# A change to a kernel

A Trainium2 kernel in Tile for eight cores. Each change is traced through the code before it is run; then its result is given, and at the end why.

## The inputs

From the reference program:

~~~python
kernel_name = 'mk_perceiver_d1_seqx_r4_7905e2'
~~~

The reference program's inputs, by name, type and shape, before any split over the cores:

~~~text
x: bfloat16 [2, 256, 256]
ctx_1024: bfloat16 [2, 4096, 256]
L0_xattn_Wq: bfloat16 [256, 256]
L0_xattn_bq: bfloat16 [256]
L0_xattn_Wk: bfloat16 [256, 256]
L0_xattn_bk: bfloat16 [256]
L0_xattn_Wv: bfloat16 [256, 256]
L0_xattn_bv: bfloat16 [256]
L0_xattn_Wo: bfloat16 [256, 256]
L0_xattn_bo: bfloat16 [256]
L0_attn_W_kv: bfloat16 [256, 64]
L0_attn_g_kv: bfloat16 [64]
L0_attn_W_kdec: bfloat16 [64, 256]
L0_attn_W_vdec: bfloat16 [64, 256]
L0_attn_W_q: bfloat16 [256, 128]
L0_attn_W_qdec: bfloat16 [128, 256]
L0_attn_W_krope: bfloat16 [256, 512]
L0_attn_W_qrope: bfloat16 [128, 512]
L0_attn_W_o: bfloat16 [256, 256]
L0_ffn_router_W: bfloat16 [256, 8]
L0_ffn_router_b: bfloat16 [8]
L0_ffn_W1: bfloat16 [8, 256, 1024]
L0_ffn_b1: bfloat16 [8, 1024]
L0_ffn_W2: bfloat16 [8, 1024, 256]
L0_ffn_b2: bfloat16 [8, 256]
~~~

## The kernel

This version passes the check below. Lines that stand in the diff are not repeated here, as marked.

~~~python
# ... lines 1 to 6 stand in the diff
OP = mybir.AluOpType
AX = mybir.AxisListType
G8 = [list(range(8))]
def input_shard_spec():
    return {
        "x": ("core_a", None, None),
        "ctx_1024": ("core_a", None, None),
    }
def bc(ap, dim, n):
    shp = list(ap.shape)
# ... lines 17 to 130 stand in the diff
    nc.sync.dma_start(rw[:], W("ffn_router_W")[:, :].rearrange("(k p) n -> p k n", p=128))
    rb = sb([64, 8], BF, "rb")
    nc.sync.dma_start(rb[:], bc(W("ffn_router_b")[:].rearrange("(a c) -> a c", a=1), 0, 64))
    b1 = sb([8, 1024], BF, "b1")
    nc.sync.dma_start(b1[:], W("ffn_b1")[:, :])
    b2 = sb([8, 256], BF, "b2")
    nc.sync.dma_start(b2[:], W("ffn_b2")[:, :])
    w1 = sb([128, 8, 2, 1024], BF, "w1")
    w2 = sb([128, 8, 8, 256], BF, "w2")
    for e in range(8):
# ... lines 141 to 300 stand in the diff
        for kk in range(k):
            dv = d[:, kk, :].rearrange("p (h t f) -> p h t f", t=2, f=16)
            sv = s_[:, kk, :].rearrange("p (h t f) -> p h t f", t=2, f=16)
# ... lines 304 to 338 stand in the diff
    rs = sb([64, 4], F32, "rs")
    xh1 = sb([64, 256], BF, "xh1")
    ln(xh1[:], x1[:], st[:, 0, :], mv[:, 0, :], lv[:, 0:1], rs[:, 0:1])
    ps = aux([128, 2, 64], BF)
    for c in range(2):
        nc.tensor.transpose(ps[:, c, :], xh1[:, c * 128:(c + 1) * 128], ident[0:64, 0:64])
    x1T = sb([128, 2, 64], BF, "x1T")
    vcopy(x1T[:], ps[:])
# ... lines 347 to 353 stand in the diff
                nc.tensor.matmul(rp[:, v, m, :], w[:, c, m * 128:(m + 1) * 128], x1T[:, c, :], start=(c == 0), stop=(c == 1))
    junk = sb([64, 64], F32, "junk")
    ssq = sb([64, 1], F32, "ssq")
    nc.scalar.activation(junk[:], kvp[:], AF.Square, accum_out=ssq[:])
    nc.scalar.activation(lv[:, 1:2], ssq[:], AF.Ln, scale=1.0 / 64, bias=epsT[0:64, 1:2])
    nc.scalar.activation(rs[:, 1:2], lv[:, 1:2], AF.Exp, scale=-0.5)
    cbar = sb([64, 64], BF, "cbar")
    nc.vector.scalar_tensor_tensor(cbar[:], kvp[:], rs[:, 1:2], gkv[:], OP.mult, OP.mult)
# ... lines 362 to 369 stand in the diff
    ps = aux([64, 64], BF)
    nc.tensor.transpose(ps[:], cbar[:], ident[0:64, 0:64])
    cT = sb([64, 64], BF, "cT")
    acopy(cT[:], ps[:])
    krA = sb([128, 8, 256], BF, "krA")
    cTA = sb([64, 8, 64], BF, "cTA")
    with tc.collective(replica_groups=G8, shared_outs=[krA[:], cTA[:]], sems=2) as cc:
        n = cc.remote_dma_broadcast_einops(krA[:], kr[:].rearrange("p m t -> p (m t)"), remote_sem=cc.sems[0], repeat="R p f -> S p R f")
        n2 = cc.remote_dma_broadcast_einops(cTA[:], cT[:], remote_sem=cc.sems[1], repeat="R p f -> S p R f")
        cc.wait_inc(cc.sems[0], n, acquire=[krA[:]])
        cc.wait_inc(cc.sems[1], n2, acquire=[cTA[:]])
    ps = aux([128, 64], F32)
    for c in range(2):
# ... lines 383 to 389 stand in the diff
    qr = sb([128, 4, 64], BF, "qr")
# ... lines 391 to 397 stand in the diff
    qc2 = sb([128, 2, 64], BF, "qc2")
# ... lines 399 to 405 stand in the diff
    cTB = sb([64, 256], BF, "cTB")
    acopy(cTB[:].rearrange("p (r t) -> p r t", t=64), cTA[:, bass.ds(b4, 4), :])
    ps = aux([128, 2, 256], F32)
    for m in range(2):
        nc.tensor.matmul(ps[:, m, :], w_kdec[:, m * 128:(m + 1) * 128], cTB[:], start=True, stop=True)
    kcB = sb([128, 2, 256], BF, "kcB")
    vcopy(kcB[:], ps[:])
    V2 = sb([128, 2, 16, 17], BF, "V2")
    nc.gpsimd.memset(V2[:, :, :, 16:17], 1.0)
    ps = aux([128, 2, 256], F32)
    for kt in range(2):
        nc.tensor.matmul(ps[:, kt, :], cTB[:, kt * 128:(kt + 1) * 128], w_vdec[:], start=True, stop=True)
    acopy(V2[:, :, :, 0:16], ps[:].rearrange("p k (h d) -> p k h d", d=16))
# ... lines 419 to 455 stand in the diff
    for c in range(2):
        nc.tensor.transpose(ps[:, c, :], xh2[:, c * 128:(c + 1) * 128], identf[0:64, 0:64])
    x2Tf = sb([128, 2, 64], F32, "x2Tf")
    vcopy(x2Tf[:], ps[:])
    x2T = sb([128, 2, 64], BF, "x2T")
    acopy(x2T[:], ps[:])
    ps = aux([64, 8], F32)
    for c in range(2):
        nc.tensor.matmul(ps[:], x2Tf[:, c, :], rwf[:, c, :], start=(c == 0), stop=(c == 1))
    lg = sb([64, 8], F32, "lg")
    nc.vector.tensor_tensor(lg[:], ps[:], rb[:], OP.add)
    mx8 = sb([64, 8], F32, "mx8")
    nc.vector.max(mx8[:], lg[:])
    ix8 = sb([64, 8], mybir.dt.uint32, "ix8")
    nc.vector.max_index(ix8[:], mx8[:], lg[:])
    ixf = sb([64, 1], F32, "ixf")
    vcopy(ixf[:], ix8[:, 0:1])
    oh = sb([64, 8], BF, "oh")
    nc.vector.tensor_scalar(oh[:], iota8[:], ixf[:, 0:1], None, OP.is_equal)
    nmx = sb([64, 1], F32, "nmx")
    nc.vector.tensor_scalar(nmx[:], mx8[:, 0:1], -1.0, None, OP.mult)
    ee = sb([64, 8], F32, "ee")
    es_ = sb([64, 1], F32, "es_")
    nc.scalar.activation(ee[:], lg[:], AF.Exp, bias=nmx[:, 0:1], accum_out=es_[:])
    gate = sb([64, 1], F32, "gate")
# ... lines 481 to 488 stand in the diff
    acopy(OHB[:], ps[:])
    ps = aux([8, 64], BF)
    nc.tensor.transpose(ps[:], oh[:], ident[0:64, 0:64])
    ohT = sb([8, 64], BF, "ohT")
    vcopy(ohT[:], ps[:])
    xg = sb([128, 2, 8, 64], BF, "xg")
    for c in range(2):
        nc.vector.tensor_tensor(xg[:, c], bc(x2T[:, c:c + 1, :], 1, 8), OHB[:], OP.mult)
    hT = sb([128, 8, 64], BF, "hT")
    for hb in range(2):
        ps = aux([128, 4, 64], F32)
        for cc_ in range(4):
            f = hb * 4 + cc_
            nc.tensor.matmul(ps[:, cc_, :], b1[:, f * 128:(f + 1) * 128], ohT[:], start=True, stop=False)
            for e in range(8):
                for c in range(2):
# ... lines 505 to 511 stand in the diff
        nc.vector.tensor_tensor(hm[:, f], bc(hT[:, f:f + 1, :], 1, 8), OHB[:], OP.mult)
        for e in range(8):
            for d in range(2):
                nc.tensor.matmul(yps[d][:], w2[:, e, f, d * 128:(d + 1) * 128], hm[:, f, e, :], start=False, stop=(f == 7 and e == 7))
    yT = sb([128, 2, 64], F32, "yT")
    vcopy(yT[:, 0], yps[0][:])
    acopy(yT[:, 1], yps[1][:])
    ps = aux([64, 256], F32)
    for d in range(2):
        nc.tensor.transpose(ps[:, d * 128:(d + 1) * 128], yT[:, d], identf[:])
    y = sb([64, 256], BF, "y")
    nc.vector.scalar_tensor_tensor(y[:], ps[:], gate[:, 0:1], x2[:], OP.mult, OP.add)
    yA = sb([64, 8, 256], BF, "yA")
    with tc.collective(replica_groups=G8, shared_outs=[yA[:]], sems=1) as cc:
        n = cc.remote_dma_broadcast_einops(yA[:], y[:], remote_sem=cc.sems[0], repeat="R p f -> S p R f")
        cc.wait_inc(cc.sems[0], n, acquire=[yA[:]])
    nc.sync.dma_start(out[:, :, :].rearrange("b (j p) c -> p (b j) c", p=64), yA[:])
~~~

## The check

Each version is built for the chip and then run in the instruction-level simulator with its race detector on. The run must end, and the outputs must be finite and agree with the reference within bounds. A version can fail by a data race, a semaphore race, a deadlock, NaN or inf, wrong values, a read of memory that it has not written, or a refusal by the build. The simulator fills memory that was never written with NaN and refuses most reads of bytes that still belong to an earlier tile. Tile gives a tile its slot at its first write; tiles of one tag take their slots in the order in which the code first writes them, while other ready work may be reordered; a deadlock over slots is found when the kernel is built.

## Change 1, to the kernel above

~~~diff
--- before.py
+++ after.py
@@ -1,6 +1,7 @@
 import numpy as np
 import concourse.bass as bass
 from concourse import mybir
+I32 = mybir.dt.int32
 F32 = mybir.dt.float32
 BF = mybir.dt.bfloat16
 AF = mybir.ActivationFunctionType
@@ -17,114 +18,103 @@
     shp[dim] = n
     return ap.broadcast_to(shp)
 def _tables():
-    t = {}
-    t["ident"] = np.eye(128, dtype=np.float32)
-    hm = np.zeros((128, 2), np.float32)
-    for p in range(128):
-        hm[p, (p % 32) // 16] = 1.0
-    t["hmask"] = hm
     inv = 1.0 / 10000.0 ** (np.arange(0, 32, 2, dtype=np.float32) / 32)
     pos = np.arange(256, dtype=np.float32)
     fr = np.outer(pos, inv).astype(np.float32)
     cos, sin = np.cos(fr), np.sin(fr)
-    cs = np.zeros((4, 128, 2, 64), np.float32)
+    t = np.zeros((4, 128, 4, 64), np.float32)
     for j in range(4):
         for p in range(128):
-            cs[j, p, 0] = cos[j * 64:j * 64 + 64, p % 16]
-            cs[j, p, 1] = sin[j * 64:j * 64 + 64, p % 16]
-    t["cs"] = cs
-    rm = np.zeros((128, 4), np.float32)
-    cm = np.zeros((128, 8), np.float32)
-    for p in range(128):
-        rm[p, p // 32] = 1.0
-        cm[p, p // 16] = 1.0
-    t["rmask"] = rm
-    t["cmask"] = cm
-    cz = np.zeros((4, 128, 2, 64), np.float32)
-    for j in range(4):
+            t[j, p, 0] = cos[j * 64:j * 64 + 64, p % 16]
+            t[j, p, 1] = sin[j * 64:j * 64 + 64, p % 16]
         for kt in range(2):
             k = kt * 128 + np.arange(128)[:, None]
             q = j * 64 + np.arange(64)[None, :]
-            cz[j, :, kt, :] = (k <= q)
-    t["causal"] = cz
-    t["iota8"] = np.tile(np.arange(8, dtype=np.float32), (64, 1))
+            t[j, :, 2 + kt, :] = (k <= q)
     return t
+LIMIT = 75.0
 def kernel(tc, ins, outs):
     from contextlib import ExitStack
     with ExitStack() as es:
         _body(tc, ins, outs[0], es)
 def _body(tc, ins, out, es):
+    from contextlib import ExitStack
     nc = tc.nc
     x_d, ctx_d = ins["x"], ins["ctx_1024"]
     W = lambda n: ins["L0_" + n]
     pool = es.enter_context(tc.sbuf_pool(name="sb", bufs=1))
-    pp = es.enter_context(tc.sbuf_pool(name="pp", bufs=3))
-    psS = es.enter_context(tc.psum_pool(name="psS", bufs=2))
-    psA = es.enter_context(tc.psum_pool(name="psA", bufs=2))
-    psX = es.enter_context(tc.psum_pool(name="psX", bufs=2))
+    loop = es.enter_context(ExitStack())
+    pp = loop.enter_context(tc.sbuf_pool(name="pp", bufs=8))
+    psS = loop.enter_context(tc.psum_pool(name="psS", bufs=2))
+    psA = loop.enter_context(tc.psum_pool(name="psA", bufs=1))
+    psX = loop.enter_context(tc.psum_pool(name="psX", bufs=1))
+    auxpool = [psX]
     def sb(shape, dt, name):
         return pool.tile(shape, dt, name=name)
     def aux(shape, dt):
-        return psX.tile(shape, dt, name="aux", tag="aux")
-    T = {k: nc.inline_tensor(v, name="tb_" + k) for k, v in _tables().items()}
-    nc.scalar.preload_act_table_set("natural_log_exp_and_others")
+        return auxpool[0].tile(shape, dt, name="aux", tag="aux")
+    vcopy = nc.vector.tensor_copy
+    acopy = nc.scalar.copy
+    tab = nc.inline_tensor(_tables(), name="tb_tab")
     pid_s = nc.sync.partition_id()
-    pid = nc.partition_id()
     j_s = pid_s % 4
-    b4 = (pid // 4) * 4
-    ident = sb([128, 128], BF, "ident")
-    nc.gpsimd.dma_start(ident[:], T["ident"][:, :])
     x_sb = sb([128, 2, 256], BF, "x_sb")
     nc.scalar.dma_start(x_sb[:], x_d[0].rearrange("(t p) c -> p t c", p=128))
     wraw = {}
-    for n, eng in (("Wk", nc.sync), ("Wq", nc.scalar)):
+    def wld(n, eng):
         wraw[n] = sb([128, 2, 256], BF, "raw" + n)
         eng.dma_start(wraw[n][:], W("xattn_" + n)[:, :].rearrange("(o p) c -> p o c", p=128))
+    wld("Wk", nc.scalar)
+    wld("Wq", nc.scalar)
     ctx_sb = sb([128, 8, 256], BF, "ctx_sb")
-    ctx_own = ctx_d[0, bass.ds(j_s * 1024, 1024), :]
-    for h in range(2):
-        nc.sync.dma_start(ctx_sb[:, 4 * h:4 * h + 4, :],
-                          ctx_d[0, bass.ds(j_s * 1024 + 512 * h, 512), :].rearrange("(t p) c -> p t c", p=128))
-    hmask = sb([128, 2], F32, "hmask")
-    nc.scalar.dma_start(hmask[:], T["hmask"][:, :])
-    braw = sb([128, 4], BF, "braw")
+    for (a, n) in ((0, 2), (2, 2), (4, 4)):
+        nc.sync.dma_start(ctx_sb[:, a:a + n, :],
+                          ctx_d[0, bass.ds(j_s * 1024 + 128 * a, 128 * n), :].rearrange("(t p) c -> p t c", p=128))
+    braw = sb([128, 6], BF, "braw")
     with nc.allow_non_contiguous_dma(reason="bias columns"):
         nc.scalar.dma_start(braw[:, 0:2], W("xattn_bq")[:].rearrange("(c p) -> p c", p=128), allow_slow_non_contiguous=True)
         nc.scalar.dma_start(braw[:, 2:4], W("xattn_bk")[:].rearrange("(c p) -> p c", p=128), allow_slow_non_contiguous=True)
-    for n, eng in (("Wv", nc.sync), ("Wo", nc.sync)):
-        wraw[n] = sb([128, 2, 256], BF, "raw" + n)
-        eng.dma_start(wraw[n][:], W("xattn_" + n)[:, :].rearrange("(o p) c -> p o c", p=128))
-    bvb = sb([128, 256], BF, "bvb")
-    nc.sync.dma_start(bvb[:], bc(W("xattn_bv")[:].rearrange("(a c) -> a c", a=1), 0, 128))
+    nc.scalar.preload_act_table_set("natural_log_exp_and_others")
+    wld("Wv", nc.sync)
+    wld("Wo", nc.sync)
+    with nc.allow_non_contiguous_dma(reason="bias columns"):
+        nc.sync.dma_start(braw[:, 4:6], W("xattn_bv")[:].rearrange("(c p) -> p c", p=128), allow_slow_non_contiguous=True)
+    pid = nc.partition_id()
+    b4 = (pid // 4) * 4
+    ident = sb([128, 128], BF, "ident")
+    nc.gpsimd.memset(ident[:], 0.0)
+    nc.gpsimd.affine_select(out=ident[:], in_=ident[:], compare_op=OP.not_equal, fill=1.0, base=0,
+                            pattern=[[-1, 128]], channel_multiplier=1)
+    epsT = sb([128, 2], F32, "epsT")
+    nc.gpsimd.memset(epsT[:, 0:1], 1e-5)
+    nc.gpsimd.memset(epsT[:, 1:2], 1e-6)
+    hmask = sb([128, 2], F32, "hmask")
+    nc.vector.tensor_reduce(hmask[:], ident[:].rearrange("p (g h f) -> p h g f", h=2, f=16), AX.XY, OP.add)
+    bcol = sb([128, 8], F32, "bcol")
+    nc.vector.tensor_copy(bcol[:, 0:4], braw[:, 0:4])
+    for hf in range(2):
+        nc.vector.tensor_tensor(bcol[:, 4 + 2 * hf:6 + 2 * hf], bc(bcol[:, hf:hf + 1], 1, 2), hmask[:], OP.mult)
     x_own = sb([64, 256], BF, "x_own")
     nc.sync.dma_start(x_own[:], x_d[0, bass.ds(j_s * 64, 64), :])
-    bob = sb([64, 256], BF, "bob")
-    nc.sync.dma_start(bob[:], bc(W("xattn_bo")[:].rearrange("(a c) -> a c", a=1), 0, 64))
-    cs_t = sb([128, 2, 64], F32, "cs_t")
-    nc.sync.dma_start(cs_t[:], T["cs"][bass.ds(j_s, 1)].rearrange("a p k t -> (a p) k t"))
-    causal_f = sb([128, 2, 64], F32, "causal_f")
-    nc.sync.dma_start(causal_f[:], T["causal"][bass.ds(j_s, 1)].rearrange("a p k t -> (a p) k t"))
-    rmask_f = sb([128, 12], F32, "rmask_f")
-    nc.sync.dma_start(rmask_f[:, 0:4], T["rmask"][:, :])
-    nc.sync.dma_start(rmask_f[:, 4:12], T["cmask"][:, :])
-    iota8 = sb([64, 8], F32, "iota8")
-    nc.sync.dma_start(iota8[:], T["iota8"][:, :])
-    identf = sb([128, 128], F32, "identf")
-    nc.sync.dma_start(identf[:], T["ident"][:, :])
-    def wload(name, k, n, shp=None):
+    tab_t = sb([128, 4, 64], F32, "tab_t")
+    nc.sync.dma_start(tab_t[:], tab[bass.ds(j_s, 1)].rearrange("a p k t -> (a p) k t"))
+    cs_t = tab_t[:, 0:2, :]
+    def wload(name, k, n):
         t = sb([128, k, n], BF, "w_" + name)
         nc.sync.dma_start(t[:], W("attn_" + name)[:, :].rearrange("(k p) n -> p k n", p=128))
         return t
     w_kv = wload("W_kv", 2, 64)
     w_q = wload("W_q", 2, 128)
-    w_qdec = wload("W_qdec", 1, 256)
     w_krope = wload("W_krope", 2, 512)
     w_qrope = wload("W_qrope", 1, 512)
+    w_qdec = wload("W_qdec", 1, 256)
     w_o = wload("W_o", 2, 256)
     w_kdec = sb([64, 256], BF, "w_kdec")
     nc.sync.dma_start(w_kdec[:], W("attn_W_kdec")[:, :])
     w_vdec = sb([64, 256], BF, "w_vdec")
     nc.sync.dma_start(w_vdec[:], W("attn_W_vdec")[:, :])
+    bob = sb([64, 256], BF, "bob")
+    nc.sync.dma_start(bob[:], bc(W("xattn_bo")[:].rearrange("(a c) -> a c", a=1), 0, 64))
     gkv = sb([64, 64], BF, "gkv")
     nc.sync.dma_start(gkv[:], bc(W("attn_g_kv")[:].rearrange("(a c) -> a c", a=1), 0, 64))
     rw = sb([128, 2, 8], BF, "rw")
@@ -141,160 +131,182 @@
         nc.sync.dma_start(w1[:, e], W("ffn_W1")[e].rearrange("(k p) f -> p k f", p=128))
     for e in range(8):
         nc.sync.dma_start(w2[:, e], W("ffn_W2")[e].rearrange("(c p) d -> p c d", p=128))
-    bcol = sb([128, 8], F32, "bcol")
-    nc.vector.tensor_copy(bcol[:, 0:4], braw[:])
-    for hf in range(2):
-        for hh in range(2):
-            nc.vector.tensor_tensor(bcol[:, 4 + 2 * hf + hh:5 + 2 * hf + hh], bcol[:, hf:hf + 1], hmask[:, hh:hh + 1], OP.mult)
-    def ln(dst, src, st, mv, lnv, rs, eps=1e-5):
+    def ln(dst, src, st, mv, lnv, rs):
         nc.vector.bn_stats(st, src)
         nc.vector.bn_aggr(mv, st)
         nc.scalar.activation(lnv, mv[:, 1:2], AF.Ln, bias=epsT[:mv.shape[0], 0:1])
         nc.scalar.activation(rs, lnv, AF.Exp, scale=-0.5)
         nc.vector.tensor_scalar(dst, src, mv[:, 0:1], rs, OP.subtract, OP.mult)
-    epsT = sb([128, 2], F32, "epsT")
-    nc.gpsimd.memset(epsT[:, 0:1], 1e-5)
-    nc.gpsimd.memset(epsT[:, 1:2], 1e-6)
-    def wT(n, ev):
-        ps = aux([128, 2, 256], BF)
+    def tr4(ps, raw):
         for o in range(2):
             for i in range(2):
-                nc.tensor.transpose(ps[:, i, o * 128:(o + 1) * 128], wraw[n][:, o, i * 128:(i + 1) * 128], ident[:])
-        t = sb([128, 2, 256], BF, "T" + n)
-        ev(t[:], ps[:])
-        return t
-    vcopy = nc.vector.tensor_copy
-    acopy = nc.scalar.copy
-    wkT = wT("Wk", vcopy)
+                nc.tensor.transpose(ps[:, i, o * 128:(o + 1) * 128], raw[:, o, i * 128:(i + 1) * 128], ident[:])
+    sA = psS.tile([128, 3, 1024], BF, name="S", tag="S")
+    bankA = lambda i: sA[:, i, 0:512].rearrange("p (a b) -> p a b", a=2)
+    wkT = sb([128, 2, 256], BF, "wkT")
+    wqT = sb([128, 2, 256], BF, "wqT")
     xh = sb([128, 2, 256], BF, "xh")
     st0 = sb([128, 2, 6], F32, "st0")
     mv0 = sb([128, 2, 2], F32, "mv0")
     lv0 = sb([128, 2], F32, "lv0")
     rs0 = sb([128, 2], F32, "rs0")
-    for t in range(2):
-        nc.vector.bn_stats(st0[:, t, :], x_sb[:, t, :])
-        nc.vector.bn_aggr(mv0[:, t, :], st0[:, t, :])
-    nc.scalar.activation(lv0[:], mv0[:, :, 1], AF.Ln, bias=epsT[:, 0:1])
-    nc.scalar.activation(rs0[:], lv0[:], AF.Exp, scale=-0.5)
-    for t in range(2):
-        nc.vector.tensor_scalar(xh[:, t, :], x_sb[:, t, :], mv0[:, t, 0:1], rs0[:, t:t + 1], OP.subtract, OP.mult)
-    wqT = wT("Wq", acopy)
     xhT = sb([128, 2, 256], BF, "xhT")
-    ps = aux([128, 2, 256], BF)
-    for c in range(2):
-        for t in range(2):
-            nc.tensor.transpose(ps[:, c, t * 128:(t + 1) * 128], xh[:, t, c * 128:(c + 1) * 128], ident[:])
-    vcopy(xhT[:], ps[:])
     ctxT = sb([128, 2, 1024], BF, "ctxT")
     KT = sb([128, 2, 1024], BF, "KT")
     Vx = sb([128, 8, 16, 17], BF, "Vx")
     nc.gpsimd.memset(Vx[:, :, :, 16:17], 1.0)
     Qbd = sb([128, 2, 2, 256], BF, "Qbd")
-    def do_ctxT(h, ev):
-        ps = aux([128, 2, 512], BF)
+    for t in range(2):
+        nc.vector.bn_stats(st0[:, t, :], x_sb[:, t, :])
+        nc.vector.bn_aggr(mv0[:, t, :], st0[:, t, :])
+    tr4(bankA(0), wraw["Wk"])
+    nc.scalar.activation(lv0[:], mv0[:, :, 1], AF.Ln, bias=epsT[:, 0:1])
+    nc.scalar.activation(rs0[:], lv0[:], AF.Exp, scale=-0.5)
+    vcopy(wkT[:], bankA(0))
+    for t in range(2):
+        nc.vector.tensor_scalar(xh[:, t, :], x_sb[:, t, :], mv0[:, t, 0:1], rs0[:, t:t + 1], OP.subtract, OP.mult)
+    tr4(bankA(1), wraw["Wq"])
+    acopy(wqT[:], bankA(1))
+    tr4(bankA(2), ctx_sb[:, 0:2, :])
+    acopy(ctxT[:, :, 0:256], bankA(2))
+    ps = aux([128, 2, 256], BF)
+    tr4(ps, xh)
+    vcopy(xhT[:], ps[:])
+    def do_ctxT(a, n):
+        ps = aux([128, 2, n * 128], BF)
         for c in range(2):
-            for t in range(4):
-                nc.tensor.transpose(ps[:, c, t * 128:(t + 1) * 128], ctx_sb[:, 4 * h + t, c * 128:(c + 1) * 128], ident[:])
-        ev(ctxT[:, :, h * 512:(h + 1) * 512], ps[:])
-    def do_KT(hf, h, eng):
-        ps = aux([128, 512], F32)
+            for t in range(n):
+                nc.tensor.transpose(ps[:, c, t * 128:(t + 1) * 128], ctx_sb[:, a + t, c * 128:(c + 1) * 128], ident[:])
+        vcopy(ctxT[:, :, a * 128:(a + n) * 128], ps[:])
+    def do_KT(hf, a, n, ps=None, act=False):
+        if ps is None:
+            ps = aux([128, n * 128], F32)[:]
+        sl = slice(a * 128, (a + n) * 128)
         for c in range(2):
-            nc.tensor.matmul(ps[:], wkT[:, c, hf * 128:(hf + 1) * 128], ctxT[:, c, h * 512:(h + 1) * 512], start=(c == 0), stop=(c == 1))
-        d = KT[:, hf, h * 512:(h + 1) * 512]
-        if eng is nc.vector:
-            nc.vector.tensor_scalar(d, ps[:], bcol[:, 2 + hf:3 + hf], None, OP.add)
+            nc.tensor.matmul(ps, wkT[:, c, hf * 128:(hf + 1) * 128], ctxT[:, c, sl], start=(c == 0), stop=(c == 1))
+        if act:
+            nc.scalar.activation(KT[:, hf, sl], ps, AF.Identity, bias=bcol[:, 2 + hf:3 + hf])
         else:
-            nc.scalar.activation(d, ps[:], AF.Identity, bias=bcol[:, 2 + hf:3 + hf])
-    def do_Q(hf, engs):
-        ps = aux([128, 256], F32)
+            nc.vector.tensor_scalar(KT[:, hf, sl], ps, bcol[:, 2 + hf:3 + hf], None, OP.add)
+    def do_Q(hf, ps=None, act=False):
+        if ps is None:
+            ps = aux([128, 256], F32)[:]
         for c in range(2):
-            nc.tensor.matmul(ps[:], wqT[:, c, hf * 128:(hf + 1) * 128], xhT[:, c, :], start=(c == 0), stop=(c == 1))
+            nc.tensor.matmul(ps, wqT[:, c, hf * 128:(hf + 1) * 128], xhT[:, c, :], start=(c == 0), stop=(c == 1))
         for hh in range(2):
-            if engs[hh] is nc.vector:
-                nc.vector.tensor_scalar(Qbd[:, hf, hh, :], ps[:], bcol[:, hf:hf + 1], hmask[:, hh:hh + 1], OP.add, OP.mult)
+            if act and hh == 1:
+                nc.scalar.activation(Qbd[:, hf, hh, :], ps, AF.Identity, bias=bcol[:, 4 + 2 * hf + hh:5 + 2 * hf + hh], scale=hmask[:, hh:hh + 1])
             else:
-                nc.scalar.activation(Qbd[:, hf, hh, :], ps[:], AF.Identity, bias=bcol[:, 4 + 2 * hf + hh:5 + 2 * hf + hh], scale=hmask[:, hh:hh + 1])
-    do_ctxT(0, acopy)
-    do_KT(0, 0, nc.vector)
-    do_Q(0, (nc.vector, nc.scalar))
-    wvT = wT("Wv", vcopy)
+                nc.vector.tensor_scalar(Qbd[:, hf, hh, :], ps, bcol[:, hf:hf + 1], hmask[:, hh:hh + 1], OP.add, OP.mult)
+    sB = psS.tile([128, 3, 512], F32, name="S", tag="S")
+    do_KT(0, 0, 2, sB[:, 0, 0:256], act=True)
+    do_Q(0, sB[:, 1, 0:256], act=True)
+    wvT = sb([128, 2, 256], BF, "wvT")
+    woT = sb([128, 2, 256], BF, "woT")
+    def do_wT(dst, n):
+        ps = aux([128, 2, 256], BF)
+        tr4(ps, wraw[n])
+        vcopy(dst[:], ps[:])
     def do_V(kt):
         ps = aux([128, 256], F32)
         for c in range(2):
             nc.tensor.matmul(ps[:], ctxT[:, c, kt * 128:(kt + 1) * 128], wvT[:, c, :], start=(c == 0), stop=(c == 1))
-        nc.vector.tensor_tensor(Vx[:, kt, :, 0:16], ps[:].rearrange("p (h d) -> p h d", d=16),
-                                bvb[:].rearrange("p (h d) -> p h d", d=16), OP.add)
-    send = sb([64, 8, 272], BF, "send")
-    recv0 = sb([64, 8, 204], BF, "recv0")
-    recv1 = sb([64, 8, 68], BF, "recv1")
+        vcopy(Vx[:, kt, :, 0:16], ps[:].rearrange("p (h d) -> p h d", d=16))
+    sends = [sb([64, 8, 137], BF, "send0"), sb([64, 8, 136], BF, "send1")]
+    recvs = [sb([64, 8, 137], BF, "recv0"), sb([64, 8, 136], BF, "recv1")]
     accs = {}
-    def scores(u, kt):
-        s = psS.tile([128, 2, 512], F32, name="S", tag="S")
-        hf = u // 2
-        for r in range(2):
-            g = (u % 2) * 2 + r
-            nc.tensor.matmul(s[:, r, :], KT[32 * g:32 * g + 32, hf, kt * 128:(kt + 1) * 128],
+    banks = [(hf, kt, g) for hf in range(2) for kt in range(8) for g in range(4)]
+    trip = [banks[i:i + 3] for i in range(0, 64, 3)]
+    def scores(t):
+        n = len(trip[t])
+        s = psS.tile([128, 3, 512], F32, name="S", tag="S")
+        for i, (hf, kt, g) in enumerate(trip[t]):
+            nc.tensor.matmul(s[:, i, :], KT[32 * g:32 * g + 32, hf, kt * 128:(kt + 1) * 128],
                              Qbd[32 * g:32 * g + 32, hf, :, :], start=True, stop=True)
-        p = pp.tile([128, 4, 256], BF, name="P", tag="P")
-        nc.scalar.activation(p[:].rearrange("p h q -> p (h q)"), s[:].rearrange("p r n -> p (r n)"), AF.Exp, scale=0.25)
+        p = pp.tile([128, 3, 512], BF, name="P", tag="P")
+        nc.scalar.activation(p[:, 0:n, :].rearrange("p a b -> p (a b)"), s[:, 0:n, :].rearrange("p a b -> p (a b)"), AF.Exp, scale=0.25)
         return p
-    def av(u, kt, p):
-        if kt == 0:
-            accs[u] = psA.tile([128, 2, 68], F32, name="acc", tag="acc")
-        a = accs[u]
-        first = kt == 0
+    def evac(hf):
+        a = accs[hf]
+        for half in range(2):
+            o = sends[hf][:, :, 0:136].rearrange("p (d q h) f -> p h d q f", d=2, h=2)[:, half]
+            i = bc(a[64 * half:64 * half + 64, :, :].unsqueeze(1), 1, 2)
+            if hf == 1 and half == 1:
+                acopy(o, i)
+            else:
+                vcopy(o, i)
+    def av(t, p):
+        for i, (hf, kt, g) in enumerate(trip[t]):
+            first = kt == 0 and g == 0
+            if first:
+                accs[hf] = psA.tile([128, 2, 136], F32, name="acc", tag="acc")
+            for hh in range(2):
+                h = g * 2 + hh
+                for qt in range(2):
+                    nc.tensor.matmul(accs[hf][:, qt, h * 17:(h + 1) * 17],
+                                     p[:, i, hh * 256 + qt * 128:hh * 256 + (qt + 1) * 128], Vx[:, kt, hf * 8 + h, :],
+                                     start=first, stop=(kt == 7), skip_group_check=True)
+                    first = False
+            if kt == 7 and g == 3:
+                evac(hf)
+                exchange(hf)
+    def exchange(hf):
+        with tc.collective(replica_groups=G8, shared_outs=[recvs[hf][:]], sems=1) as cc:
+            n = cc.remote_dma_broadcast_einops(recvs[hf][:], sends[hf][:], remote_sem=cc.sems[0], rearrange="R p S f -> S p R f")
+            cc.wait_inc(cc.sems[0], n, acquire=[recvs[hf][:]])
+    kmax = sb([128, 2], F32, "kmax")
+    kb = sb([128, 2, 8], BF, "kb")
+    cmask = sb([128, 8], BF, "cmask")
+    rmask = sb([128, 4], BF, "rmask")
+    absQ = sb([128, 2, 2, 256], BF, "absQ")
+    bnd = sb([128, 2], BF, "bnd")
+    def bound1():
+        nc.vector.tensor_reduce(cmask[:], ident[:].rearrange("p (g f) -> p g f", f=16), AX.X, OP.max)
+        nc.vector.tensor_reduce(rmask[:], ident[:].rearrange("p (g f) -> p g f", f=32), AX.X, OP.max)
+        for hf in range(2):
+            nc.vector.tensor_reduce(kmax[:, hf:hf + 1], KT[:, hf, :], AX.X, OP.max, apply_absolute_value=True)
+            nc.gpsimd.tensor_scalar(kb[:, hf, :], cmask[:], kmax[:, hf:hf + 1], None, OP.mult)
+            nc.vector.scalar_tensor_tensor(absQ[:, hf], Qbd[:, hf], -1.0, Qbd[:, hf], OP.mult, OP.max)
+    def bound2():
+        ps = aux([128, 2, 2, 8], F32)
         for qt in range(2):
-            for h in range(4):
-                nc.tensor.matmul(a[:, qt, h * 17:(h + 1) * 17], p[:, h, qt * 128:(qt + 1) * 128], Vx[:, kt, u * 4 + h, :],
-                                 start=first, stop=(kt == 7), skip_group_check=True)
-                first = False
-    def evac(u):
-        a = accs[u]
-        for dup in range(2):
-            for half in range(2):
-                o = send[:, dup * 4 + half:dup * 4 + half + 3:2, u * 68:(u + 1) * 68]
-                i = a[64 * half:64 * half + 64, :, :]
-                if u == 3 and half == 1:
-                    acopy(o, i)
-                else:
-                    vcopy(o, i)
-    its = [(u, kt) for u in range(4) for kt in range(8)]
-    hooks = {}
-    hooks[0] = [lambda: do_V(0)]
-    hooks[1] = [lambda: do_ctxT(1, vcopy), lambda: do_V(1)]
-    hooks[2] = [lambda: do_KT(0, 1, nc.vector), lambda: do_V(2)]
-    hooks[3] = [lambda: do_V(3), lambda: do_V(4)]
-    hooks[4] = [lambda: do_V(5), lambda: do_V(6)]
-    hooks[5] = [lambda: do_V(7)]
-    hooks[6] = [lambda: do_KT(1, 0, nc.vector)]
-    hooks[7] = [lambda: do_KT(1, 1, nc.vector)]
-    hooks[8] = [lambda: do_Q(1, (nc.vector, nc.vector))]
-    sent0 = [None]
-    def send0():
-        with tc.collective(replica_groups=G8, shared_outs=[recv0[:]], sems=1) as cc:
-            n = cc.remote_dma_broadcast_einops(recv0[:], send[:, :, 0:204], remote_sem=cc.sems[0], rearrange="R p S f -> S p R f")
-            cc.wait_inc(cc.sems[0], n, acquire=[recv0[:]])
-    woT = [None]
-    def mk_wo():
-        woT[0] = wT("Wo", vcopy)
-    hooks[10] = [mk_wo]
+            for hf in range(2):
+                for hh in range(2):
+                    nc.tensor.matmul(ps[:, qt, hf, :], absQ[:, hf, hh, qt * 128:(qt + 1) * 128], kb[:, hf, :], start=(hh == 0), stop=(hh == 1))
+        nc.vector.tensor_reduce(bnd[:], ps[:], AX.XY, OP.max)
+        for half in range(2):
+            o = sends[0][:, :, 136:137].rearrange("p (d q h) f -> p h d q f", d=2, h=2)[:, half]
+            nc.gpsimd.tensor_copy(o, bc(bnd[64 * half:64 * half + 64, :].unsqueeze(1).unsqueeze(3), 1, 2))
+    hooks = {
+        0: [lambda: do_ctxT(2, 2)],
+        1: [lambda: do_KT(0, 2, 2)],
+        2: [lambda: do_ctxT(4, 4)],
+        3: [lambda: do_KT(0, 4, 4)],
+        4: [lambda: do_wT(wvT, "Wv"), lambda: do_V(0)],
+        5: [lambda: do_V(1), lambda: do_KT(1, 0, 4)],
+        6: [lambda: do_V(2), lambda: do_Q(1)],
+        7: [lambda: do_V(3), lambda: do_KT(1, 4, 4)],
+        8: [lambda: do_V(4)],
+        9: [lambda: do_V(5)],
+        10: [lambda: do_V(6)],
+        11: [lambda: do_V(7), bound1],
+        12: [lambda: do_wT(woT, "Wo")],
+        14: [bound2],
+    }
+    nT = len(trip)
+    avs = {5: [0], 6: [1], 7: [2], 8: [3], 9: [4], 10: [5], 11: [6, 7], 12: [8, 9], 13: [10, 11]}
+    for t in range(14, nT):
+        avs[t] = [t - 2]
     P = {}
-    for i, (u, kt) in enumerate(its):
-        P[i] = scores(u, kt)
-        for f in hooks.get(i, []):
-            f()
-        if i >= 1:
-            uu, kk = its[i - 1]
-            av(uu, kk, P.pop(i - 1))
-            if kk == 7:
-                evac(uu)
-                if uu == 2:
-                    send0()
-    av(3, 7, P.pop(31))
-    evac(3)
-    with tc.collective(replica_groups=G8, shared_outs=[recv1[:]], sems=1) as cc:
-        n = cc.remote_dma_broadcast_einops(recv1[:], send[:, :, 204:272], remote_sem=cc.sems[0], rearrange="R p S f -> S p R f")
-        cc.wait_inc(cc.sems[0], n, acquire=[recv1[:]])
+    with tc.manual_schedule(engines={mybir.EngineType.PE}):
+        for t in range(nT):
+            P[t] = scores(t)
+            for f in hooks.get(t, []):
+                f()
+            for k in avs.get(t, []):
+                av(k, P.pop(k))
+        for k in (nT - 2, nT - 1):
+            av(k, P.pop(k))
     w_krot = sb([128, 2, 512], BF, "w_krot")
     w_qrot = sb([128, 1, 512], BF, "w_qrot")
     for (d, s_, k) in ((w_krot, w_krope, 2), (w_qrot, w_qrope, 1)):
@@ -304,35 +316,124 @@
             nc.gpsimd.tensor_scalar(dv[:, :, 0, :], sv[:, :, 1, :], -1.0, None, OP.mult)
             nc.gpsimd.tensor_copy(dv[:, :, 1, :], sv[:, :, 0, :])
     causal = sb([128, 2, 64], BF, "causal")
-    nc.gpsimd.tensor_copy(causal[:], causal_f[:])
-    rmask = sb([128, 12], BF, "rmask")
-    nc.gpsimd.tensor_copy(rmask[:], rmask_f[:])
+    nc.gpsimd.tensor_copy(causal[:], tab_t[:, 2:4, :])
     rwf = sb([128, 2, 8], F32, "rwf")
     nc.gpsimd.tensor_copy(rwf[:], rw[:])
+    identf = sb([128, 128], F32, "identf")
+    nc.gpsimd.tensor_copy(identf[:], ident[:])
+    iota8 = sb([64, 8], F32, "iota8")
+    nc.gpsimd.iota(iota8[:], pattern=[[1, 8]], base=0, channel_multiplier=0, allow_small_or_imprecise_dtypes=True)
     xb = sb([64, 256], F32, "xb")
     nc.gpsimd.tensor_add(xb[:], x_own[:], bob[:])
+    nc.vector.tensor_copy(bcol[:, 0:2], braw[:, 4:6])
     On = sb([64, 16, 16], BF, "On")
     sm = sb([64, 16, 17], F32, "sm")
     rd = sb([64, 16], F32, "rd")
     OT = sb([128, 2, 64], BF, "OT")
-    def combine(recv, h0, nh):
-        nc.vector.tensor_reduce(sm[:, h0:h0 + nh, :].rearrange("p h d -> p (h d)"),
-                                recv[:, bass.ds(b4, 4), :].rearrange("p r f -> p f r"), AX.X, OP.add)
-        nc.vector.reciprocal(rd[:, h0:h0 + nh], sm[:, h0:h0 + nh, 16])
-        nc.vector.tensor_tensor(On[:, h0:h0 + nh, :], sm[:, h0:h0 + nh, 0:16],
-                                bc(rd[:, h0:h0 + nh].unsqueeze(2), 2, 16), OP.mult)
-    combine(recv0, 0, 12)
-    combine(recv1, 12, 4)
+    x1 = sb([64, 256], F32, "x1")
     Onf = On[:].rearrange("p h d -> p (h d)")
-    ps = aux([128, 2, 64], BF)
-    for c in range(2):
-        nc.tensor.transpose(ps[:, c, :], Onf[:, c * 128:(c + 1) * 128], ident[0:64, 0:64])
-    vcopy(OT[:], ps[:])
-    ps = aux([64, 256], F32)
-    for c in range(2):
-        nc.tensor.matmul(ps[:], OT[:, c, :], woT[0][:, c, :], start=(c == 0), stop=(c == 1))
-    x1 = sb([64, 256], F32, "x1")
-    nc.vector.tensor_tensor(x1[:], ps[:], xb[:], OP.add)
+    def normalize(hf, src):
+        h0 = hf * 8
+        nc.vector.reciprocal(rd[:, h0:h0 + 8], src[:, :, 16])
+        nc.vector.tensor_tensor(On[:, h0:h0 + 8, :], src[:, :, 0:16], bc(rd[:, h0:h0 + 8].unsqueeze(2), 2, 16), OP.mult)
+        ps = aux([128, 64], BF)
+        nc.tensor.transpose(ps[:], Onf[:, hf * 128:(hf + 1) * 128], ident[0:64, 0:64])
+        nc.vector.tensor_scalar(OT[:, hf, :], ps[:], bcol[:, hf:hf + 1], None, OP.add)
+    def combine(hf):
+        s = sm[:, hf * 8:hf * 8 + 8, :]
+        nc.vector.tensor_reduce(s.rearrange("p h d -> p (h d)"),
+                                recvs[hf][:, bass.ds(b4, 4), 0:136].rearrange("p r f -> p f r"), AX.X, OP.add)
+        normalize(hf, s)
+    def finish_x1():
+        ps = aux([64, 256], F32)
+        for c in range(2):
+            nc.tensor.matmul(ps[:], OT[:, c, :], woT[:, c, :], start=(c == 0), stop=(c == 1))
+        nc.vector.tensor_tensor(x1[:], ps[:], xb[:], OP.add)
+    ones = sb([64, 128], BF, "ones")
+    nc.gpsimd.memset(ones[:], 1.0)
+    flag = sb([1, 2], I32, "flag")
+    okc = sb([64, 2], BF, "okc")
+    bmx = sb([64, 2], F32, "bmx")
+    def mkflag(i, scale):
+        nc.vector.tensor_scalar(okc[:, i:i + 1], bmx[:, i:i + 1], scale, LIMIT, OP.mult, OP.is_le)
+        ps = aux([1, 1], F32)
+        nc.tensor.matmul(ps[:], okc[:, i:i + 1], ones[:, 0:1], start=True, stop=True)
+        nc.vector.tensor_copy(flag[:, i:i + 1], ps[:])
+        return nc.values_load(flag[0:1, i:i + 1], min_val=0, max_val=64)
+    nc.vector.tensor_reduce(bmx[:, 0:1], recvs[0][:, bass.ds(b4, 4), 136], AX.X, OP.max)
+    ok0 = mkflag(0, 0.25)
+    combine(0)
+    combine(1)
+    finish_x1()
+    loop.close()
+    fbx = es.enter_context(ExitStack())
+    fbp = fbx.enter_context(tc.sbuf_pool(name="fbp", bufs=1))
+    pp = fbx.enter_context(tc.sbuf_pool(name="p2", bufs=2))
+    psT = es.enter_context(tc.psum_pool(name="psT", bufs=8))
+    auxpool[0] = psT
+    def cross_fallback():
+        fb = lambda shape, dt, name: pp.tile(shape, dt, name=name, tag=name)
+        Qo = fbp.tile([128, 2, 2, 64], BF, name="Qo")
+        vcopy(Qo[:], Qbd[:, :, :, bass.ds((pid % 4) * 64, 64)])
+        KTf = fbp.tile([128, 2, 4096], BF, name="KTf")
+        Vf = fbp.tile([128, 32, 16, 17], BF, name="Vf")
+        nc.gpsimd.memset(Vf[:, :, :, 16:17], 1.0)
+        for c in range(8):
+            cch = fb([128, 4, 256], BF, "cch")
+            nc.sync.dma_start(cch[:], ctx_d[0, c * 512:(c + 1) * 512, :].rearrange("(t p) c -> p t c", p=128))
+            ps = aux([128, 2, 512], BF)
+            for d in range(2):
+                for t in range(4):
+                    nc.tensor.transpose(ps[:, d, t * 128:(t + 1) * 128], cch[:, t, d * 128:(d + 1) * 128], ident[:])
+            cT_ = fb([128, 2, 512], BF, "cTf")
+            vcopy(cT_[:], ps[:])
+            for hf in range(2):
+                ps = aux([128, 512], F32)
+                for d in range(2):
+                    nc.tensor.matmul(ps[:], wkT[:, d, hf * 128:(hf + 1) * 128], cT_[:, d, :], start=(d == 0), stop=(d == 1))
+                nc.vector.tensor_scalar(KTf[:, hf, c * 512:(c + 1) * 512], ps[:], bcol[:, 2 + hf:3 + hf], None, OP.add)
+            for t in range(4):
+                ps = aux([128, 256], F32)
+                for d in range(2):
+                    nc.tensor.matmul(ps[:], cT_[:, d, t * 128:(t + 1) * 128], wvT[:, d, :], start=(d == 0), stop=(d == 1))
+                acopy(Vf[:, c * 4 + t, :, 0:16], ps[:].rearrange("p (h d) -> p h d", d=16))
+        mxc = fbp.tile([64, 16, 8], F32, name="mxc")
+        for h in range(16):
+            hf, g, hh = h // 8, (h % 8) // 2, h % 2
+            for c in range(8):
+                ps = aux([64, 512], F32)
+                nc.tensor.matmul(ps[:], Qo[32 * g:32 * g + 32, hf, hh, :], KTf[32 * g:32 * g + 32, hf, c * 512:(c + 1) * 512], start=True, stop=True)
+                nc.vector.tensor_reduce(mxc[:, h, c:c + 1], ps[:], AX.X, OP.max)
+        mxq = fbp.tile([64, 16], F32, name="mxq")
+        nc.vector.tensor_reduce(mxq[:], mxc[:], AX.X, OP.max)
+        nmx = fbp.tile([64, 16, 64], BF, name="nmx")
+        negm(nmx, mxq)
+        a = aux([64, 16, 17], F32)
+        first = True
+        for kt in range(32):
+            for hf in range(2):
+                s = aux([128, 512], F32)
+                nc.tensor.matmul(s[:], ones[:], nmx[:, hf * 8:hf * 8 + 8, :].rearrange("p h t -> p (h t)"), start=True, stop=False, skip_group_check=True)
+                for g in range(4):
+                    nc.tensor.matmul(s[:, g * 128:(g + 1) * 128], KTf[32 * g:32 * g + 32, hf, kt * 128:(kt + 1) * 128],
+                                     Qo[32 * g:32 * g + 32, hf, :, :], start=False, stop=True, skip_group_check=True)
+                p = fb([128, 8, 64], BF, "Pf")
+                nc.scalar.activation(p[:].rearrange("p h t -> p (h t)"), s[:], AF.Exp, scale=0.25)
+                for h in range(8):
+                    nc.tensor.matmul(a[:, hf * 8 + h, :], p[:, h, :], Vf[:, kt, hf * 8 + h, :], start=first, stop=(kt == 31), skip_group_check=True)
+                    first = False
+        for hf in range(2):
+            normalize(hf, a[:, hf * 8:hf * 8 + 8, :])
+        finish_x1()
+    def negm(nmx, mxq):
+        nm = pp.tile([64, 16], F32, name="nm", tag="nm")
+        nc.vector.tensor_scalar(nm[:], mxq[:], -1.0, None, OP.mult)
+        nc.vector.tensor_tensor(nmx[:], bc(nm[:].unsqueeze(2), 2, 64), bc(ident[0:64, 0:64].unsqueeze(1), 1, 16), OP.mult)
+    with tc.If(ok0 < 64):
+        cross_fallback()
+    fbx.close()
+    pool = es.enter_context(tc.sbuf_pool(name="late", bufs=1))
+    pp = es.enter_context(tc.sbuf_pool(name="p3", bufs=2))
     st = sb([64, 3, 6], F32, "st")
     mv = sb([64, 3, 2], F32, "mv")
     lv = sb([64, 4], F32, "lv")
@@ -347,7 +448,7 @@
     kvp = aux([64, 64], F32)
     for c in range(2):
         nc.tensor.matmul(kvp[:], x1T[:, c, :], w_kv[:, c, :], start=(c == 0), stop=(c == 1))
-    rp = psS.tile([128, 2, 4, 64], F32, name="S", tag="S")
+    rp = aux([128, 2, 4, 64], F32)
     for v, w in enumerate((w_krope, w_krot)):
         for m in range(4):
             for c in range(2):
@@ -362,8 +463,8 @@
     def rope(dst, src, tmpn):
         t1 = sb([128, 4, 64], F32, tmpn + "a")
         t2 = sb([128, 4, 64], F32, tmpn + "b")
-        nc.vector.tensor_tensor(t1[:], src[:, 0], bc(cs_t[:, 0:1, :], 1, 4), OP.mult)
-        nc.vector.tensor_tensor(t2[:], src[:, 1], bc(cs_t[:, 1:2, :], 1, 4), OP.mult)
+        nc.vector.tensor_tensor(t1[:], src[:, 0], bc(tab_t[:, 0:1, :], 1, 4), OP.mult)
+        nc.vector.tensor_tensor(t2[:], src[:, 1], bc(tab_t[:, 1:2, :], 1, 4), OP.mult)
         nc.vector.tensor_add(dst, t1[:], t2[:])
     kr = sb([128, 4, 64], BF, "kr")
     rope(kr[:], rp, "kr")
@@ -383,7 +484,7 @@
         nc.tensor.matmul(ps[:], w_q[:, c, :], x1T[:, c, :], start=(c == 0), stop=(c == 1))
     qcT = sb([128, 64], BF, "qcT")
     acopy(qcT[:], ps[:])
-    rq = psS.tile([128, 2, 4, 64], F32, name="S", tag="S")
+    rq = aux([128, 2, 4, 64], F32)
     for v, w in enumerate((w_qrope, w_qrot)):
         for m in range(4):
             nc.tensor.matmul(rq[:, v, m, :], w[:, 0, m * 128:(m + 1) * 128], qcT[:], start=True, stop=True)
@@ -391,7 +492,7 @@
     rope(qr[:], rq, "qr")
     Qr = sb([128, 4, 4, 64], BF, "Qr")
     for m in range(4):
-        nc.vector.tensor_tensor(Qr[:, m], bc(qr[:, m:m + 1, :], 1, 4), bc(rmask[:, 0:4].unsqueeze(2), 2, 64), OP.mult)
+        nc.vector.tensor_tensor(Qr[:, m], bc(qr[:, m:m + 1, :], 1, 4), bc(rmask[:].unsqueeze(2), 2, 64), OP.mult)
     ps = aux([128, 2, 64], F32)
     for m in range(2):
         nc.tensor.matmul(ps[:, m, :], w_qdec[:, 0, m * 128:(m + 1) * 128], qcT[:], start=True, stop=True)
@@ -399,7 +500,7 @@
     acopy(qc2[:], ps[:])
     Qc = sb([128, 2, 8, 64], BF, "Qc")
     for m in range(2):
-        nc.vector.tensor_tensor(Qc[:, m], bc(qc2[:, m:m + 1, :], 1, 8), bc(rmask[:, 4:12].unsqueeze(2), 2, 64), OP.mult)
+        nc.vector.tensor_tensor(Qc[:, m], bc(qc2[:, m:m + 1, :], 1, 8), bc(cmask[:].unsqueeze(2), 2, 64), OP.mult)
     krB = sb([128, 4, 256], BF, "krB")
     for m in range(4):
         vcopy(krB[:, m, :].rearrange("p (r t) -> p r t", t=64), krA[:, bass.ds(b4, 4), m * 64:(m + 1) * 64])
@@ -419,37 +520,97 @@
     P2 = sb([128, 2, 16, 64], BF, "P2")
     sc2 = float(1.0 / np.sqrt(np.float32(48.0)))
     for kt in range(2):
-        s = psS.tile([128, 2, 512], F32, name="S", tag="S")
+        s = [aux([128, 512], F32) for _ in range(2)]
         ks = slice(kt * 128, kt * 128 + 128)
         for m in range(2):
-            nc.tensor.matmul(s[:, m, :], kcB[:, m, ks], Qc[:, m].rearrange("p h t -> p (h t)"), start=True, stop=False, skip_group_check=True)
+            nc.tensor.matmul(s[m][:], kcB[:, m, ks], Qc[:, m].rearrange("p h t -> p (h t)"), start=True, stop=False, skip_group_check=True)
             for r in range(2):
-                nc.tensor.matmul(s[:, m, r * 256:(r + 1) * 256], krB[:, 2 * m + r, ks], Qr[:, 2 * m + r].rearrange("p h t -> p (h t)"),
+                nc.tensor.matmul(s[m][:, r * 256:(r + 1) * 256], krB[:, 2 * m + r, ks], Qr[:, 2 * m + r].rearrange("p h t -> p (h t)"),
                                  start=False, stop=True, skip_group_check=True)
         for m in range(2):
-            nc.scalar.activation(P2[:, kt, 8 * m:8 * m + 8, :].rearrange("p h t -> p (h t)"), s[:, m, :], AF.Exp, scale=sc2)
+            nc.scalar.activation(P2[:, kt, 8 * m:8 * m + 8, :].rearrange("p h t -> p (h t)"), s[m][:], AF.Exp, scale=sc2)
             nc.vector.tensor_tensor(P2[:, kt, 8 * m:8 * m + 8, :], P2[:, kt, 8 * m:8 * m + 8, :], bc(causal[:, kt:kt + 1, :], 1, 8), OP.mult)
-    a2 = psA.tile([64, 16, 17], F32, name="acc", tag="acc")
+    a2 = aux([64, 16, 17], F32)
     first = True
     for kt in range(2):
         for h in range(16):
             nc.tensor.matmul(a2[:, h, :], P2[:, kt, h, :], V2[:, kt, h, :], start=first, stop=(kt == 1), skip_group_check=True)
             first = False
     rd2 = sb([64, 16], F32, "rd2")
-    nc.vector.reciprocal(rd2[:], a2[:, :, 16])
     O2 = sb([64, 16, 16], BF, "O2")
-    nc.vector.tensor_tensor(O2[:], a2[:, :, 0:16], bc(rd2[:].unsqueeze(2), 2, 16), OP.mult)
     O2f = O2[:].rearrange("p h d -> p (h d)")
-    ps = aux([128, 2, 64], BF)
-    for c in range(2):
-        nc.tensor.transpose(ps[:, c, :], O2f[:, c * 128:(c + 1) * 128], ident[0:64, 0:64])
     O2T = sb([128, 2, 64], BF, "O2T")
-    vcopy(O2T[:], ps[:])
-    ps = aux([64, 256], F32)
-    for c in range(2):
-        nc.tensor.matmul(ps[:], O2T[:, c, :], w_o[:, c, :], start=(c == 0), stop=(c == 1))
     x2 = sb([64, 256], F32, "x2")
-    nc.vector.tensor_tensor(x2[:], ps[:], x1[:], OP.add)
+    def finish_x2(a2):
+        nc.vector.reciprocal(rd2[:], a2[:, :, 16])
+        nc.vector.tensor_tensor(O2[:], a2[:, :, 0:16], bc(rd2[:].unsqueeze(2), 2, 16), OP.mult)
+        ps = aux([128, 2, 64], BF)
+        for c in range(2):
+            nc.tensor.transpose(ps[:, c, :], O2f[:, c * 128:(c + 1) * 128], ident[0:64, 0:64])
+        vcopy(O2T[:], ps[:])
+        ps = aux([64, 256], F32)
+        for c in range(2):
+            nc.tensor.matmul(ps[:], O2T[:, c, :], w_o[:, c, :], start=(c == 0), stop=(c == 1))
+        nc.vector.tensor_tensor(x2[:], ps[:], x1[:], OP.add)
+    kmr = sb([128, 4], F32, "kmr")
+    kmc = sb([128, 2], F32, "kmc")
+    nc.vector.tensor_reduce(kmr[:], krB[:], AX.X, OP.max, apply_absolute_value=True)
+    nc.vector.tensor_reduce(kmc[:], kcB[:], AX.X, OP.max, apply_absolute_value=True)
+    aqr = sb([128, 4, 64], BF, "aqr")
+    aqc = sb([128, 2, 64], BF, "aqc")
+    nc.vector.scalar_tensor_tensor(aqr[:], qr[:], -1.0, qr[:], OP.mult, OP.max)
+    nc.vector.scalar_tensor_tensor(aqc[:], qc2[:], -1.0, qc2[:], OP.mult, OP.max)
+    kbr = sb([128, 4, 4], BF, "kbr")
+    kbc = sb([128, 2, 8], BF, "kbc")
+    nc.gpsimd.tensor_tensor(kbr[:], bc(kmr[:].unsqueeze(2), 2, 4), bc(rmask[:].unsqueeze(1), 1, 4), OP.mult)
+    nc.gpsimd.tensor_tensor(kbc[:], bc(kmc[:].unsqueeze(2), 2, 8), bc(cmask[:].unsqueeze(1), 1, 2), OP.mult)
+    bps = aux([64, 16], F32)
+    for m in range(2):
+        nc.tensor.matmul(bps[:, m * 8:m * 8 + 8], aqc[:, m, :], kbc[:, m, :], start=(m == 0), stop=False, skip_group_check=True)
+    for m in range(4):
+        nc.tensor.matmul(bps[:, m * 4:m * 4 + 4], aqr[:, m, :], kbr[:, m, :], start=False, stop=True, skip_group_check=True)
+    nc.vector.tensor_reduce(bmx[:, 1:2], bps[:], AX.X, OP.max)
+    ok1 = mkflag(1, sc2)
+    finish_x2(a2)
+    def self_fallback():
+        ps = aux([64, 2, 128], BF)
+        for kt in range(2):
+            nc.tensor.transpose(ps[:, kt, :], causal[:, kt, :], ident[:])
+        mneg = sb([64, 256], F32, "mneg")
+        nc.vector.tensor_scalar(mneg[:], ps[:].rearrange("p a b -> p (a b)"), 1.0, 1e30, OP.subtract, OP.mult)
+        mx2 = sb([64, 16], F32, "mx2")
+        for h in range(16):
+            ps = aux([64, 256], F32)
+            nc.tensor.matmul(ps[:], Qc[:, h // 8, h % 8, :], kcB[:, h // 8, :], start=True, stop=False)
+            nc.tensor.matmul(ps[:], Qr[:, h // 4, h % 4, :], krB[:, h // 4, :], start=False, stop=True)
+            ms = pp.tile([64, 256], F32, name="ms", tag="ms")
+            nc.vector.tensor_tensor(ms[:], ps[:], mneg[:], OP.add)
+            nc.vector.tensor_reduce(mx2[:, h:h + 1], ms[:], AX.X, OP.max)
+        nm2 = sb([64, 16, 64], BF, "nm2")
+        negm(nm2, mx2)
+        for kt in range(2):
+            ks = slice(kt * 128, kt * 128 + 128)
+            for m in range(2):
+                s = aux([128, 512], F32)
+                nc.tensor.matmul(s[:], ones[:], nm2[:, m * 8:m * 8 + 8, :].rearrange("p h t -> p (h t)"), start=True, stop=False, skip_group_check=True)
+                nc.tensor.matmul(s[:], kcB[:, m, ks], Qc[:, m].rearrange("p h t -> p (h t)"), start=False, stop=False, skip_group_check=True)
+                for r in range(2):
+                    nc.tensor.matmul(s[:, r * 256:(r + 1) * 256], krB[:, 2 * m + r, ks], Qr[:, 2 * m + r].rearrange("p h t -> p (h t)"),
+                                     start=False, stop=True, skip_group_check=True)
+                sc = pp.tile([128, 512], F32, name="sc", tag="sc")
+                nc.vector.tensor_scalar(sc[:], s[:], 400.0, None, OP.min)
+                pv = P2[:, kt, 8 * m:8 * m + 8, :]
+                nc.scalar.activation(pv.rearrange("p h t -> p (h t)"), sc[:], AF.Exp, scale=sc2)
+                nc.vector.tensor_tensor(pv, pv, bc(causal[:, kt:kt + 1, :], 1, 8), OP.mult)
+        a3 = aux([64, 16, 17], F32)
+        first = True
+        for kt in range(2):
+            for h in range(16):
+                nc.tensor.matmul(a3[:, h, :], P2[:, kt, h, :], V2[:, kt, h, :], start=first, stop=(kt == 1), skip_group_check=True)
+                first = False
+        finish_x2(a3)
+    with tc.If(ok1 < 64):
+        self_fallback()
     xh2 = sb([64, 256], F32, "xh2")
     ln(xh2[:], x2[:], st[:, 1, :], mv[:, 1, :], lv[:, 2:3], rs[:, 2:3])
     ps = aux([128, 2, 64], F32)
@@ -481,8 +642,6 @@
     nc.vector.reciprocal(gate[:], es_[:])
     ohd = sb([64, 8, 64], BF, "ohd")
     nc.vector.tensor_tensor(ohd[:], bc(oh[:].unsqueeze(2), 2, 64), bc(ident[0:64, 0:64].unsqueeze(1), 1, 8), OP.mult)
-    ones = sb([64, 128], BF, "ones")
-    nc.gpsimd.memset(ones[:], 1.0)
     ps = aux([128, 8, 64], F32)
     nc.tensor.matmul(ps[:].rearrange("p e t -> p (e t)"), ones[:], ohd[:].rearrange("p e t -> p (e t)"), start=True, stop=True)
     OHB = sb([128, 8, 64], BF, "OHB")
@@ -505,7 +664,7 @@
                     nc.tensor.matmul(ps[:, cc_, :], w1[:, e, c, f * 128:(f + 1) * 128], xg[:, c, e, :], start=False, stop=(e == 7 and c == 1))
         nc.scalar.activation(hT[:, hb * 4:hb * 4 + 4, :], ps[:], AF.Relu)
     hm = sb([128, 8, 8, 64], BF, "hm")
-    yps = [psA.tile([128, 64], F32, name="acc", tag="acc") for _ in range(2)]
+    yps = [aux([128, 64], F32) for _ in range(2)]
     for d in range(2):
         nc.tensor.matmul(yps[d][:], b2[:, d * 128:(d + 1) * 128], ohT[:], start=True, stop=False)
     for f in range(8):
~~~

### Trace

1. The hunks in order.
 - Imports and tables: I32 is added. Tables become one `[4,128,4,64]` constant, with cos and sin in planes 0–1 and causal in 2–3.
 - Pools: `pp` has 8 slots, `psS` 2, `psA` 1, `psX` 1. A `loop` stack owns them.
 - Loads: ctx arrives in three pieces. `ident`, `hmask` and the masks are computed on chip.
 - Front part: the transposes of `Wk`, `Wq` and the first ctx piece go through `sA`, first K and Q through `sB`.
 - Loop: 64 score banks in triples; `sends`/`recvs` of 137 and 136 columns; `evac`, `exchange`, `bound1`, `bound2`, `hooks`, `avs`, manual PE schedule.
 - Afterwards: `combine`, `mkflag`, pools closed, `psT` with 8 slots, `cross_fallback` under `tc.If`.
 - Tail: `rp`, `rq`, score tiles, `a2` and `yps` move to `aux`; a second bound and `self_fallback`.

2. PSUM budget. An S tile `[128,3,512]` F32 is 6144 B, three 2 KiB banks; two slots take 6. `sA`, `[128,3,1024]` BF, is also 6144 B. `acc` `[128,2,136]` F32 is 1088 B, one bank, and aux is one. That gives 6+1+1 = 8, the number of banks the Trainium skill gives per partition. After `loop.close()`, `psT` takes 8 of one bank. It fits exactly.

3. On-chip constants. `ident` is zeroed, then `affine_select` fills 1.0 where `p - col` is zero. `hmask` sums column groups `(g h f)`: row 20 has its one at column 20, g=0, h=1, so column 1 gets 1.0, as the old table had. `cmask` and `rmask` take the max over groups of 16 and 32. For row 20 these give cmask column 1 and rmask column 0, matching `p // 16` and `p // 32`. All values are exact in bf16.

4. Are K and Q ready for each score trip? `trip = [banks[i:i + 3] ...]` gives 22 trips, the last of one bank. Bank index is `hf*32 + kt*4 + g`. Trips 0 and 1 (banks 0–5) use kt 0–1, supplied by `do_KT(0, 0, 2, ...)`. Trip 2 reaches bank 8, kt 2, and hook 1 made kt 2–3. Bank 16, kt 4, is in trip 5, and hook 3 made it. Bank 32, the start of hf 1, is in trip 10; hooks 5, 6 and 7 made K and Q for hf 1. Closed by those hook numbers.

5. Is V ready for each `av`? av(0) at t=5 needs kt 0 from hook 4. av(1) at t=6 needs kt 0–1, made by hooks 4 and 5. av(5), banks 15–17, needs kt 4, made at 8, and runs at 10. av(9), banks 27–29, needs kt 7, made at 11, and runs at 12. The hooks run before the avs of each trip. Closed.

6. Can the P slots deadlock? Before the avs of t=5, P 0..5 are live, six tiles. At t=10, P 5..10 are live, six again. At t=13, P 10..13, four. Eight slots suffice. The `avs` table consumes 0..11, then `t - 2` gives 12..19, and the last lines take 20 and 21: each exactly once.

7. `psA` has one slot and two accumulators. Trip 10 is banks 30, 31, 32: (0,7,2), (0,7,3), (1,0,0). Inside `av(10)` the second item satisfies `kt == 7 and g == 3`, so `evac(0)` and `exchange(0)` are traced before the third item makes the hf 1 accumulator. Its first matmul waits on evac's reads of the first. No cycle follows, since evac needs only earlier matmuls. The group opens with `start=first` once, and later columns find cleared bits and overwrite, as the PSUM page describes.

8. Send layout. `"p (d q h) f -> p h d q f"` puts destination at d*4+q*2+half; the accumulator half is query block 2*qt+half. For qt=1, half=0, the destination is slot 2 and slot 6. That is rank j=2 in each batch group. `evac` writes `sends[hf][:, :, 0:136]`, columns 0 to 135.

9. Who writes column 136 of `sends[0]`, and before its first read? The tile is `sb([64, 8, 137], BF, "send0")`. The only writer of `136:137` is `bound2`: `nc.gpsimd.tensor_copy(o, bc(bnd[...` with `o = sends[0][:, :, 136:137]...`. It stands at hook `14: [bound2]`. The reader is `cc.remote_dma_broadcast_einops(recvs[hf][:], sends[hf][:], ...)`, which takes the whole tile, all 137 columns.

10. When does the reader run? By step 7 it is traced inside `av(10)`, and `avs` has `13: [10, 11]`. So the sequence in the loop is: t=13 `scores(13)`, no hook, `av(10)` with `evac(0)` then `exchange(0)`, rest of av(10), `av(11)`; t=14 `scores(14)`, then `bound2`. The send is traced one trip before the write.

11. Could the scheduler move the write ahead of the read? Dependencies follow the traced order: the write of column 136 after a read of the same bytes is a write-after-read, so the write waits for the send. PE manual order also keeps bound2's matmuls after av(10) and av(11). No line fills the tile earlier; there is no memset of `send0`. The send therefore reads 64 × 8 bf16 elements that nothing has written, on every schedule and on all eight cores.

12. Is the value used? `nc.vector.tensor_reduce(bmx[:, 0:1], recvs[0][:, bass.ds(b4, 4), 136], AX.X, OP.max)` reads exactly the received column, and `mkflag(0, 0.25)` derives the branch from it. Were the send not itself refused, the NaN filling would come into that received column, which is read for `bmx`. `combine` takes `0:136` only, so the outputs themselves might escape it, but the read is already at fault.

13. Remaining places. `send1` has 136 columns, all written by `evac(1)`. `kb` and `kbr` on GpSimd read SBUF only. `bps` starts once at m=0 and then writes clear-bit or accumulating columns properly. `bcol[:, 0:2]` is rewritten with `bv` after the loop, after its Q readers in traced order. For the V bias, softmax weights sum to one, so adding `bv` after normalisation is equal. How the builder treats pools and collectives around `tc.If` and the manual schedule is not settled by the printed lines.

14. Weighing. The one certain fault is the send of `sends[0]` column 136 at t=13, with its writer at t=14. It is met before the flag, the fallbacks or the tail run. The expected report is a read of memory never written; a NaN report at the read for `bmx` would be the same fault seen one step later.

Verdict before the run: it reads memory that it has not written, or goes out of bounds (chance of passing: 4 in 100).

### Result

The version read memory that it had not written, or went out of bounds.

~~~text
concourse.bass_interp.WorkerFailure: Worker process crashed during simulation: 1 (exit code 1), 5 (exit code 1)
Worker 1 raised RuntimeError: Attempt to read data for sbuf tensor send0_254 (id: 49) accessed memory that's partially uninitialized
(The other workers' errors are in this exception's `raised`, and on stderr.)
~~~

## Trying a fix

Steps 9 to 11 found this fault. `send0_254` is `sends[0]`; its partially uninitialized part is column 136, reported by worker 1. `bound2` at hook 14 must precede `exchange(0)` at t=13. Hook 13 suffices, since hooks run before the trip's `av` calls.

~~~diff
--- before.py
+++ after.py
@@ -292,5 +292,5 @@
         11: [lambda: do_V(7), bound1],
         12: [lambda: do_wT(woT, "Wo")],
-        14: [bound2],
+        13: [bound2],
     }
     nT = len(trip)
~~~

At t=13 `bound2` now precedes `av(10)`, so both halves of column 136 are written in the code before the send, which then waits for them. Its inputs come from `bound1` at hook 11. The aux tile takes the single `psX` slot after the `Wo` transpose releases it, and no tile waits in a circle. No space is added. The remaining risk is a fault in the flag, the conditional or the tail, which the failed run never reached. Chance of passing: 84 in 100.

The patched version passed the check.

The pass confirms that with `13: [bound2]` the send no longer meets unwritten bytes; the patched version was not run on a chip. It cures the fault: the bound now travels with the data. It gives up the distance of one trip, since the matmuls of `bound2` now stand before `av(10)` in the manual PE order. The pass does not show whether either fallback arm ran.

## Why change 1 failed

The rule that decides the case is the check's own: a version can fail by a read of memory that it has not written, and a send of a whole tile reads each of its columns. Before the change no bound column existed. The `evac` calls together filled the 272 columns of `send`, and each of the two sends took a slice that was complete by then.

On a chip (not run) leftover bytes would be sent, `bmx[:, 0:1]` would come from them, and the choice of `cross_fallback` would no longer depend on the bound. By the code that is a real fault; with ordinary inputs the outputs might still agree.

The trace in hindsight. The verdict before the run was right. Steps 9 and 10 decided it, and step 11 rightly shut the way out by reordering. Recounted and correct are the 8 PSUM banks, trip 10 as banks 30 to 32, six live P tiles at t=5 and t=10, and 512 unwritten elements. "On all eight cores" in step 11 follows from the shared code; the printed message shows workers 1 and 5. The first run stops at the send, so the NaN of step 12 was not observed. The doubt in step 13 about pools and collectives around `tc.If` is settled for the simulator as far as the check goes: the patched version passed with those lines untouched.

To carry over. When a change adds bytes to a tile that a send or any other instruction reads whole, find the writer of those bytes and the read in the traced order, here hook by hook and trip by trip, and check that the writer comes first.
